# A change to a kernel

A Trainium2 kernel in Tile. Each change is traced through the code before it is run; then its result is given, and at the end why.

## The reference

~~~python
import numpy as np
import jax
import jax.numpy as jnp
def _softmax(x, axis=-1):
    return jax.nn.softmax(x, axis=axis)
def _gelu(x):
    return jax.nn.gelu(x, approximate=True)
def _silu(x):
    return jax.nn.silu(x)
def _sigmoid(x):
    return jax.nn.sigmoid(x)
def _layernorm(x, axis=-1, eps=1e-5):
    m = jnp.mean(x, axis=axis, keepdims=True)
    v = jnp.var(x, axis=axis, keepdims=True)
    return (x - m) / jnp.sqrt(v + eps)
def _scatter_add(tgt, idx, src, axis=0):
    return tgt.at[idx].add(src)
def _segment_sum(src, seg, n):
    return jax.ops.segment_sum(src, seg, n)
kernel_name = 'mk_rec_standalone_d1_rec_d1349f'
def setup_inputs(seed: int = 0):
    np.random.seed(seed)
    _w = jnp.asarray
    def _rec_inputs():
        import jax
        import jax.numpy as jnp
        _rk = jax.random.key(seed)
        r_inputs = 7.22013e-05 + 1.00017 * jax.random.normal(jax.random.fold_in(_rk, 1), (1024, 32, 128), jnp.float32)
        return r_inputs
    r_inputs = _rec_inputs()
    def _L0_rec_setup():
        import jax, jax.numpy as jnp
        import numpy as np
        import itertools
        FIELD_SIZE = 32
        EMBED_SIZE = 128
        _pairs = np.array(list(itertools.combinations(range(FIELD_SIZE), 2)), dtype=np.int32)
        I_IDX = jnp.asarray(_pairs[:, 0])
        J_IDX = jnp.asarray(_pairs[:, 1])
        key = jax.random.key(seed)
        k1, k2 = jax.random.split(key)
        B = 2048
        P = FIELD_SIZE * (FIELD_SIZE - 1) // 2
        inputs = jax.random.normal(k1, (B, FIELD_SIZE, EMBED_SIZE), dtype=jnp.float32)
        W = jax.random.normal(k2, (P, EMBED_SIZE, EMBED_SIZE), dtype=jnp.float32) * (1.0 / np.sqrt(EMBED_SIZE))
        return {'inputs': inputs, 'W': W}
    _L0_rec_all = _L0_rec_setup()
    _L0_rec_in = {k: v for k, v in _L0_rec_all.items() if k in ('W', )}
    del _L0_rec_all
    return {
        "r_inputs": r_inputs,
        "L0_rec_W": _L0_rec_in["W"],
    }
def reference(r_inputs, L0_rec_W):
    import jax
    import jax.numpy as jnp
    def _L0_rec_ref(inputs, W):
        import jax, jax.numpy as jnp
        import numpy as np
        import itertools
        FIELD_SIZE = 32
        EMBED_SIZE = 128
        _pairs = np.array(list(itertools.combinations(range(FIELD_SIZE), 2)), dtype=np.int32)
        I_IDX = jnp.asarray(_pairs[:, 0])
        J_IDX = jnp.asarray(_pairs[:, 1])
        v_i = inputs[:, I_IDX, :]
        v_j = inputs[:, J_IDX, :]
        transformed = jnp.einsum('bpd,ped->bpe', v_i, W)
        return transformed * v_j
    y = _L0_rec_ref(r_inputs, L0_rec_W)
    return y
~~~

## The kernel

This version passes the check below.

~~~python
from contextlib import ExitStack
import concourse.bass as bass
import concourse.tile as tile
from concourse import mybir
from concourse._compat import with_exitstack
F32 = mybir.dt.float32
F32R = mybir.dt.float32r
ALU = mybir.AluOpType
P = 128
NF = 32
NQ = NF * (NF - 1) // 2
BT = 1024
HB = 512
WC = 4
EPS = 2.0**-12
NATIVE = 5
LAG = 3
def _pairs():
    return [(i, j) for i in range(NF - 2, -1, -1) for j in range(i + 1, NF)]
@with_exitstack
def kernel_body(
    ctx: ExitStack,
    tc: tile.TileContext,
    xt: bass.AP,
    wt: bass.AP,
    out: bass.AP,
):
    nc = tc.nc
    pairs = _pairs()
    nchunk = NQ // WC
    xpool = ctx.enter_context(tc.tile_pool(name="x", bufs=1))
    spool = ctx.enter_context(tc.tile_pool(name="xs", bufs=2))
    rpool = ctx.enter_context(tc.tile_pool(name="wr", bufs=4))
    wpool = ctx.enter_context(tc.tile_pool(name="ws", bufs=3))
    tpool = ctx.enter_context(tc.tile_pool(name="tmp", bufs=2))
    opool = ctx.enter_context(tc.tile_pool(name="o", bufs=6))
    ppool = ctx.enter_context(tc.tile_pool(name="ps", bufs=8, space=bass.MemoryType.PSUM))
    x_sb = {}
    def load_x(f, pieces=1, eng=None):
        x_sb[f] = xpool.tile([P, BT], F32, tag=f"x{f}", name=f"x_{f}")
        s = BT // pieces
        for k in range(pieces):
            (eng or nc.sync).dma_start(out=x_sb[f][:, k * s : (k + 1) * s], in_=xt[:, f, k * s : (k + 1) * s])
    w_raw = {}
    def load_w(c, splits=(0, WC)):
        w_raw[c] = rpool.tile([P, WC, P], F32, tag="w", name=f"w_{c}")
        for a, b in zip(splits, splits[1:]):
            nc.sync.dma_start(out=w_raw[c][:, a:b, :], in_=wt[:, c * WC + a : c * WC + b, :])
    w_s = {}
    def split_w(c):
        raw = w_raw[c].rearrange("p q e -> p (q e)")
        h, l, d = [wpool.tile([P, WC * P], F32R, tag=t, name=f"{t}_{c}") for t in ("wh", "wl", "wd")]
        hs = tpool.tile([P, WC * P], F32, tag="t", name=f"whs_{c}")
        nc.scalar.mul(h, raw, 1.0 - 2.0**-13)
        nc.gpsimd.tensor_tensor(l, raw, h.bitcast(F32), ALU.subtract)
        nc.gpsimd.tensor_scalar(hs, h.bitcast(F32), EPS, 1.0, ALU.mult, ALU.mult)
        nc.gpsimd.tensor_tensor(d, l.bitcast(F32), hs, ALU.subtract)
        w_s[c] = (h, l, d)
    x_s = {}
    def split_x(f):
        h, l, d = [spool.tile([P, BT], F32R, tag=t, name=f"{t}_{f}") for t in ("xh", "xl", "xd")]
        for a in range(0, BT, HB):
            s = slice(a, a + HB)
            ls = tpool.tile([P, HB], F32, tag="t", name=f"xls_{f}_{a}")
            nc.scalar.mul(h[:, s], x_sb[f][:, s], 1.0 - 2.0**-13)
            nc.gpsimd.tensor_tensor(ls, x_sb[f][:, s], h[:, s].bitcast(F32), ALU.subtract)
            nc.gpsimd.tensor_scalar(l[:, s], ls, 1.0 / EPS, 1.0, ALU.mult, ALU.mult)
            nc.gpsimd.tensor_tensor(d[:, s], h[:, s].bitcast(F32), l[:, s].bitcast(F32), ALU.subtract)
        x_s[f] = (h, l, d)
    nq0 = NATIVE * (NATIVE + 1) // 2
    c0 = nq0 // WC
    load_w(0, (0, 1, WC))
    load_x(NF - 2, 2, nc.scalar)
    load_x(NF - 1, 2, nc.scalar)
    load_x(NF - 3)
    load_w(1)
    for f in (NF - 4, NF - 5):
        load_x(f)
    load_w(2)
    po, ots = {}, {}
    ctx.enter_context(tc.manual_schedule())
    def first(u):
        q, h = divmod(u, 2)
        i, c = pairs[q][0], q // WC
        r = slice(q % WC * P, (q % WC + 1) * P)
        s = slice(h * HB, (h + 1) * HB)
        po[u] = ppool.tile([P, HB], F32, tag="po", name=f"po_{u}")
        if q < nq0:
            nc.tensor.matmul(po[u], w_raw[c][:, q % WC, :], x_sb[i][:, s], start=True, stop=True)
        else:
            for t in (0, 1):
                nc.tensor.matmul(po[u], w_s[c][t][:, r], x_s[i][t][:, s], start=t == 0, stop=t == 1)
            nc.scalar.mul(po[u], po[u], 1.0 + EPS)
    def second(u):
        q, h = divmod(u, 2)
        i, j = pairs[q]
        r = slice(q % WC * P, (q % WC + 1) * P)
        s = slice(h * HB, (h + 1) * HB)
        if q >= nq0:
            nc.tensor.matmul(
                po[u], w_s[q // WC][2][:, r], x_s[i][2][:, s], start=False, stop=True, skip_group_check=True
            )
        if h == 0:
            ots[q] = opool.tile([P, BT], F32, tag="ot", name=f"ot_{q}")
        nc.vector.tensor_tensor(ots[q][:, s], po.pop(u), x_sb[j][:, s], ALU.mult)
        if q >= NQ - 2:
            nc.sync.dma_start(out=out[q, :, s], in_=ots[q][:, s])
        elif h == 1:
            nc.sync.dma_start(out=out[q], in_=ots[q])
    for u in range(2 * NQ + LAG):
        if u < 2 * NQ:
            q = u // 2
            i, j = pairs[q]
            c = q // WC
            if u % (2 * WC) == 0:
                if c + 3 < nchunk:
                    load_w(c + 3)
                for k in [c + 2] if c > 0 else [0, 1, 2]:
                    if c0 <= k < nchunk:
                        split_w(k)
            if u % 2 == 0 and j == i + 1:
                f = i - 4 if i < NF - 2 else NF - 6
                if f >= 0:
                    load_x(f)
                if 0 <= i - 1 < NF - 1 - NATIVE:
                    split_x(i - 1)
            first(u)
        if u >= LAG:
            second(u - LAG)
def kernel(**inputs):
    import numpy as _np
    import concourse.bacc as _bacc
    from concourse.bass_utils import run_bass_kernel_spmd as _run
    perm = _np.array([i * (2 * NF - 1 - i) // 2 + j - i - 1 for i, j in _pairs()])
    x = _np.asarray(inputs["r_inputs"])
    w = _np.asarray(inputs["L0_rec_W"])
    xt = _np.ascontiguousarray(x.transpose(2, 1, 0))
    wt = _np.ascontiguousarray(w[perm].transpose(2, 0, 1))
    nc = _bacc.Bacc("TRN2", target_bir_lowering=False, num_devices=1)
    arrays, args = {}, []
    for name, a in (("xt", xt), ("wt", wt)):
        arrays[f"in_{name}_dram"] = a
        args.append(nc.dram_tensor(f"in_{name}_dram", a.shape, mybir.dt.from_np(a.dtype), kind="ExternalInput").ap())
    args.append(nc.dram_tensor("out_0_dram", (NQ, P, BT), F32, kind="ExternalOutput").ap())
    with tile.TileContext(nc) as tc:
        kernel_body(tc, *args)
    r = _run(nc, [arrays], core_ids=[0])
    got = r.results[0]["out_0_dram"]
    y = _np.empty((BT, NQ, P), _np.float32)
    y[:, perm, :] = got.transpose(2, 0, 1)
    return y
~~~

## The check

Each version is built for the chip and then run in the instruction-level simulator with its race detector on. The run must end, and the outputs must be finite and agree with the reference within bounds. A version can fail by a data race, a semaphore race, a deadlock, NaN or inf, wrong values, a read of memory that it has not written, or a refusal by the build. The simulator fills memory that was never written with NaN and refuses most reads of bytes that still belong to an earlier tile. Tile gives a tile its slot at its first write; tiles of one tag take their slots in the order in which the code first writes them, while other ready work may be reordered; a deadlock over slots is found when the kernel is built.

## Change 1, to the kernel above

~~~diff
--- before.py
+++ after.py
@@ -14,7 +14,9 @@
 WC = 4
 EPS = 2.0**-12
 NATIVE = 5
-LAG = 3
+LAG = 2
+WLEAD = 4
+XLEAD = 3
 def _pairs():
     return [(i, j) for i in range(NF - 2, -1, -1) for j in range(i + 1, NF)]
 @with_exitstack
@@ -30,11 +32,11 @@
     nchunk = NQ // WC
     xpool = ctx.enter_context(tc.tile_pool(name="x", bufs=1))
     spool = ctx.enter_context(tc.tile_pool(name="xs", bufs=2))
-    rpool = ctx.enter_context(tc.tile_pool(name="wr", bufs=4))
+    rpool = ctx.enter_context(tc.tile_pool(name="wr", bufs=5))
     wpool = ctx.enter_context(tc.tile_pool(name="ws", bufs=3))
     tpool = ctx.enter_context(tc.tile_pool(name="tmp", bufs=2))
-    opool = ctx.enter_context(tc.tile_pool(name="o", bufs=6))
-    ppool = ctx.enter_context(tc.tile_pool(name="ps", bufs=8, space=bass.MemoryType.PSUM))
+    opool = ctx.enter_context(tc.tile_pool(name="o", bufs=5))
+    ppool = ctx.enter_context(tc.tile_pool(name="ps", bufs=4, space=bass.MemoryType.PSUM))
     x_sb = {}
     def load_x(f, pieces=1, eng=None):
         x_sb[f] = xpool.tile([P, BT], F32, tag=f"x{f}", name=f"x_{f}")
@@ -57,40 +59,50 @@
         nc.gpsimd.tensor_tensor(d, l.bitcast(F32), hs, ALU.subtract)
         w_s[c] = (h, l, d)
     x_s = {}
-    def split_x(f):
-        h, l, d = [spool.tile([P, BT], F32R, tag=t, name=f"{t}_{f}") for t in ("xh", "xl", "xd")]
-        for a in range(0, BT, HB):
-            s = slice(a, a + HB)
-            ls = tpool.tile([P, HB], F32, tag="t", name=f"xls_{f}_{a}")
-            nc.scalar.mul(h[:, s], x_sb[f][:, s], 1.0 - 2.0**-13)
-            nc.gpsimd.tensor_tensor(ls, x_sb[f][:, s], h[:, s].bitcast(F32), ALU.subtract)
-            nc.gpsimd.tensor_scalar(l[:, s], ls, 1.0 / EPS, 1.0, ALU.mult, ALU.mult)
-            nc.gpsimd.tensor_tensor(d[:, s], h[:, s].bitcast(F32), l[:, s].bitcast(F32), ALU.subtract)
-        x_s[f] = (h, l, d)
+    def split_x(f, a):
+        if a == 0:
+            x_s[f] = [spool.tile([P, BT], F32R, tag=t, name=f"{t}_{f}") for t in ("xh", "xl", "xd")]
+        s = slice(a, a + HB)
+        h, l, d = [t[:, s] for t in x_s[f]]
+        ls = tpool.tile([P, HB], F32, tag="t", name=f"xls_{f}_{a}")
+        nc.scalar.mul(h, x_sb[f][:, s], 1.0 - 2.0**-13)
+        nc.gpsimd.tensor_tensor(ls, x_sb[f][:, s], h.bitcast(F32), ALU.subtract)
+        nc.gpsimd.tensor_scalar(l, ls, 1.0 / EPS, 1.0, ALU.mult, ALU.mult)
+        nc.gpsimd.tensor_tensor(d, h.bitcast(F32), l.bitcast(F32), ALU.subtract)
     nq0 = NATIVE * (NATIVE + 1) // 2
     c0 = nq0 // WC
+    first_q = {i: q for q, (i, j) in reversed(list(enumerate(pairs)))}
+    todo = []
+    for c in range(c0, nchunk):
+        todo.append(((c - 2) * WC + 1, max(c * WC, nq0), lambda c=c: split_w(c)))
+    for i in range(NF - 2 - NATIVE, -1, -1):
+        for a in range(0, BT, HB):
+            todo.append((first_q[i + 1] + 1 if i < NF - 3 - NATIVE else 2, first_q[i], lambda i=i, a=a: split_x(i, a)))
+    todo.sort(key=lambda t: t[1])
     load_w(0, (0, 1, WC))
     load_x(NF - 2, 2, nc.scalar)
     load_x(NF - 1, 2, nc.scalar)
     load_x(NF - 3)
     load_w(1)
-    for f in (NF - 4, NF - 5):
+    for f in range(NF - 4, NF - 4 - XLEAD, -1):
         load_x(f)
-    load_w(2)
+    for c in range(2, WLEAD):
+        load_w(c)
+    ctx.enter_context(tc.manual_schedule())
     po, ots = {}, {}
-    ctx.enter_context(tc.manual_schedule())
     def first(u):
         q, h = divmod(u, 2)
         i, c = pairs[q][0], q // WC
         r = slice(q % WC * P, (q % WC + 1) * P)
         s = slice(h * HB, (h + 1) * HB)
-        po[u] = ppool.tile([P, HB], F32, tag="po", name=f"po_{u}")
+        if h == 0:
+            po[q] = ppool.tile([P, BT], F32, tag="po", name=f"po_{q}")
         if q < nq0:
-            nc.tensor.matmul(po[u], w_raw[c][:, q % WC, :], x_sb[i][:, s], start=True, stop=True)
+            nc.tensor.matmul(po[q][:, s], w_raw[c][:, q % WC, :], x_sb[i][:, s], start=True, stop=True)
         else:
             for t in (0, 1):
-                nc.tensor.matmul(po[u], w_s[c][t][:, r], x_s[i][t][:, s], start=t == 0, stop=t == 1)
-            nc.scalar.mul(po[u], po[u], 1.0 + EPS)
+                nc.tensor.matmul(po[q][:, s], w_s[c][t][:, r], x_s[i][t][:, s], start=t == 0, stop=t == 1)
+            nc.scalar.mul(po[q][:, s], po[q][:, s], 1.0 + EPS)
     def second(u):
         q, h = divmod(u, 2)
         i, j = pairs[q]
@@ -98,35 +110,33 @@
         s = slice(h * HB, (h + 1) * HB)
         if q >= nq0:
             nc.tensor.matmul(
-                po[u], w_s[q // WC][2][:, r], x_s[i][2][:, s], start=False, stop=True, skip_group_check=True
+                po[q][:, s], w_s[q // WC][2][:, r], x_s[i][2][:, s], start=False, stop=True, skip_group_check=True
             )
         if h == 0:
             ots[q] = opool.tile([P, BT], F32, tag="ot", name=f"ot_{q}")
-        nc.vector.tensor_tensor(ots[q][:, s], po.pop(u), x_sb[j][:, s], ALU.mult)
         if q >= NQ - 2:
+            nc.vector.tensor_tensor(ots[q][:, s], po[q][:, s], x_sb[j][:, s], ALU.mult)
             nc.sync.dma_start(out=out[q, :, s], in_=ots[q][:, s])
         elif h == 1:
+            nc.vector.tensor_tensor(ots[q], po.pop(q), x_sb[j], ALU.mult)
             nc.sync.dma_start(out=out[q], in_=ots[q])
     for u in range(2 * NQ + LAG):
+        q = u // 2
+        if u % (2 * WC) == 0 and q // WC + WLEAD < nchunk:
+            load_w(q // WC + WLEAD)
         if u < 2 * NQ:
-            q = u // 2
             i, j = pairs[q]
-            c = q // WC
-            if u % (2 * WC) == 0:
-                if c + 3 < nchunk:
-                    load_w(c + 3)
-                for k in [c + 2] if c > 0 else [0, 1, 2]:
-                    if c0 <= k < nchunk:
-                        split_w(k)
-            if u % 2 == 0 and j == i + 1:
-                f = i - 4 if i < NF - 2 else NF - 6
-                if f >= 0:
-                    load_x(f)
-                if 0 <= i - 1 < NF - 1 - NATIVE:
-                    split_x(i - 1)
+            if u % 2 == 0 and j == i + 1 and 0 <= i - 2 - XLEAD:
+                load_x(i - 2 - XLEAD)
             first(u)
         if u >= LAG:
             second(u - LAG)
+        if u % 2 == 1:
+            ready = [t for t in todo if t[0] <= q]
+            if ready:
+                ready[0][2]()
+                todo.remove(ready[0])
+    assert not todo
 def kernel(**inputs):
     import numpy as _np
     import concourse.bacc as _bacc
~~~

### Trace

1. Hunks in order.
 - Constants: `LAG` goes from 3 to 2, with new `WLEAD = 4`, `XLEAD = 3`.
 - Pools: `wr` 4 to 5, `o` 6 to 5, `ps` 8 to 4, and the tile in `ps` becomes [128, 1024].
 - `split_x(f, a)` handles one 512-column half per call.
 - `todo` holds (earliest q, deadline, call) triples sorted by deadline.
 - Preloads: x down to 26, and w 0 to 3.
 - `first` and `second` index `po[q][:, s]`. One vector multiply covers both halves, except for the last two pairs.
 - Loop: loads move to lead distances, and one ready split is issued after each odd `u`.

2. SBUF bytes per partition:
 - x: 32 tags × 4096 = 131072.
 - xs: 3 × 2 × 4096 = 24576.
 - wr: 5 × 2048 = 10240.
 - ws: 3 × 3 × 2048 = 18432.
 - tmp: 2 × 2048 = 4096.
 - o: 5 × 4096 = 20480.

 The sum is 208896. The Trainium skill's SBUF page gives about 208 KiB usable, which is 212992 bytes. Before the change, wr was 8192 and o was 24576, a total of 210944. The new total fits and is smaller.

3. PSUM: `ppool.tile([P, BT], F32...)` is 4096 bytes, or two banks. Four slots fill all eight banks. Each matmul writes `po[q][:, s]` with 512 fp32 values, so bank h of the slot, starting at byte 0 or 2048. No matmul crosses a bank.

4. Could `start=True` of one half wipe the other half's bits before the third matmul? At u=30 (q=15, h=0), two matmuls write bank A, then ScalarE scales A. At u=31 the start matmul writes bank B. At u=32, `second(30)` adds into A with `start=False`. The PSUM page says a first matmul clears only the bank that holds its output, and ScalarE writes leave the bits alone. A's bits are still set, so the addition is real.

5. Slot reuse in PSUM: `po[q]` is first written at u=2q and needs q-4 free. `second(2(q-4)+1)` was issued at u=2q-5, with the multiply that reads the tile. For q=19 (u=38), q=15's multiply came at u=33. The release precedes the claim in program order.

6. The wide multiply `tensor_tensor(ots[q], po.pop(q), x_sb[j], ALU.mult)` has one PSUM input and one SBUF input, all [128, 1024] fp32. It reads two banks at once. The advanced-details page states that trn2 allows one instruction to read several PSUM banks. It is issued at h=1, after the third matmuls of both halves: for q=15, `second(30)` at u=32, then `second(31)` at u=33. The half-0 contribution is therefore tracked as an earlier write of the same tile. Meanwhile TensorE and ScalarE work on q=16's banks, a different slot, so there is no same-bank contact between these two tiles, and within one tile Tile adds the order.

7. Does anything read `po` or `ots` under a missing key? `po[q]` is created at h=0 and popped at h=1. For q=494 and 495 nothing pops it, and both halves are multiplied and stored separately. `ots[q]` is created at h=0 in every case. At u=992 and 993, q=496, but `pairs[q]` and `first` sit under `u < 2 * NQ`. `load_w` is skipped, since 124+4 is not below 124. The tail is clean.

8. x loads. Preloaded: 30, 31, 29, 28, 27, 26. At the start of group i, `load_x(i - 5)` runs: i=30 loads 25 at q=0, i=29 loads 24 at q=1, i=28 loads 23 at q=3, and so on until i=5 loads 0. None is missing, and j is always above i.

9. w loads. Chunks 0 to 3 are preloaded. u=0 loads 4, filling five slots. u=8 loads 5 over chunk 0, whose native matmuls for q 0 to 3 are already issued. In general u=8c loads c+4, and a slot is free for it if c-1 has been read out. At c=4 that is chunk 3: native use q 12 to 14 is past, and `split_w(3)` must be past too, which the next step checks.

10. Does every split come before its first reader? `first_q[i]` is n(n-1)/2 with n=31-i, because the reversed enumeration leaves the smallest q: 25→15, 24→21, 23→28, 22→36, 0→465. Sorted start of `todo`: w3 (5,15), x25 twice (2,15), w4 (9,16), w5 (13,20), x24 twice (2,21), w6 (17,24), w7 (21,28), x23 twice (22,28). The condition `i < NF-3-NATIVE` is i<24, so 25 and 24 both get 2. By hand:
 - q2 x25 a=0; q3 x25 a=512; q4 x24 a=0; q5 w3; q6 x24 a=512.
 - q9 w4; q13 w5; q17 w6; q21 w7; q22 and q23 x23; q25 w8.
 - q29 w9; q30 and q31 x22; q33 w10; q37 w11.

 Each lands before its deadline. x24's raw data was loaded at q1.

11. Middle and end. Each chunk adds one job per four q, and each group of eight or more q adds two, against one slot per q. A w job has seven slots, from 4c-7 to 4c-1. An x job becomes ready one q into the preceding group. w123 has window 485 to 491, and x0 is ready at `first_q[1]+1` = 436 against 465. `todo` drains, so the assert holds. `todo.remove` matches its own tuple, as every lambda is distinct. Default arguments bind c, i and a.

12. Split slots. `split_w(c)` claims the slots of c-3, whose last reader is `second(8c-17)`. The earliest issue is at u=8c-13, after `second(8c-15)`. For w6: u=35, against w3's last `second(31)` at u=33. `split_x(23, 0)` at u=45 claims x25's slots, whose last reader `second(41)` came at u=43. The margin is positive for smaller i too: last reader 2·first_q[i+1]-1, with seconds issued through 2·first_q[i+1]+1.

13. Could waits form a cycle? Under the manual schedule every wait found (slot release, load, scale) points to an instruction written earlier. `ots` slots need the store of q-5, also earlier on the sync queue. The `t` tiles are read to completion inside each split call. There is no backward edge, so no deadlock shows.

14. New operands: `h, l, d = [t[:, s] for t in x_s[f]]` are slices, and `h.bitcast(F32)` equals the former `h[:, s].bitcast(F32)`. GpSimd touches only SBUF. The two halves write disjoint columns before any matmul of that group. Arithmetic per element is unchanged.

15. Weighing: no fault was found. The riskiest new access is the two-bank vector read of `po.pop(q)`. It is closed by its place after both `start=False` matmuls and by the four-slot, eight-bank layout. The second risk, a late split, is closed by the hand run of `todo`. The forecast is that the version should pass.

Verdict before the run: it passes the check (chance of passing: 93 in 100).

### Result

The version passed the check. It also gave the right result on a Trainium2 chip.

## Why change 1 passed

A near version deadlocked:

~~~text
DeadlockException: Deadlock detected!
Tile xh_23_268 (needed by I-272, InstActivation from kernel.py::68) is waiting for a slot of tag 'xh' of pool 'xs' (bufs=2); all of that tag's slots are held by xh_24_165, xh_25_122.
If the tiles on a line above must be live at the same time, raise bufs= for their tag or give some of them another tag.
  line 155, in kernel: with tile.TileContext(nc) as tc:
~~~

From that version to this one:

~~~diff
--- before.py
+++ after.py
@@ -75,8 +75,8 @@
     todo = []
     for c in range(c0, nchunk):
-        todo.append(((c - 2) * WC, max(c * WC, nq0), lambda c=c: split_w(c)))
+        todo.append(((c - 2) * WC + 1, max(c * WC, nq0), lambda c=c: split_w(c)))
     for i in range(NF - 2 - NATIVE, -1, -1):
         for a in range(0, BT, HB):
-            todo.append((first_q.get(i + 2, nq0) if i < NF - 3 - NATIVE else 2, first_q[i], lambda i=i, a=a: split_x(i, a)))
+            todo.append((first_q[i + 1] + 1 if i < NF - 3 - NATIVE else 2, first_q[i], lambda i=i, a=a: split_x(i, a)))
     todo.sort(key=lambda t: t[1])
     load_w(0, (0, 1, WC))
~~~

The easiest place to break was the handover of the `xs` slots. The pool has `bufs=2`, so `split_x(23, 0)` must take the slots of x25's three tiles. Their last reader is the third matmul of q=20, `second(41)`, issued at u=43; it reads `xd`, while the `xh` tile is last read by `first(41)` at u=41.

The threshold `first_q[i + 1] + 1` gives 22 for i=23. With w7 taken at q=21, x23 is split at u=45, after that reader. For every smaller i, the split likewise waits until the group two above has been read.

The near version used `first_q.get(i + 2, nq0)`, which is `first_q[25]` = 15. By hand, its job ran at q=15 (u=31), when only `second(29)` had been issued. Under `manual_schedule()`, `nc.scalar.mul(h, ...)` then waited for a slot whose remaining readers stood later in the program.

The message names this: I-272, an activation, needs `xh_23_268`, while `xh_24_165` and `xh_25_122` hold both slots. The rule comes from the message and the code: under `manual_schedule()`, a tile's first write must not precede the last use that frees its slot where that use depends on work written after that first write on the same engine.

The added `+ 1` for `split_w` was not what saved it. The old threshold puts w6 at u=33, after `second(31)` in the same trip.

The trace in hindsight. Step 12 decided it: `split_x(23, 0)` at u=45, against `second(41)` at u=43, is the exact pair that the near version reversed. Steps 10 and 11 support it with the job order and the windows. Recounted: 208896 bytes of SBUF, eight PSUM banks, w123 from 485 to 491, and x0 ready at 436 against 465. 

The result settles the build-time slot order of step 13 and the draining of `todo`. The chip run gave the right result with the two-bank read of step 6. No step rested on left-out lines.

To carry over. When work that fills a rotating tile is moved by a readiness threshold under a manual schedule, compare its earliest issue point with the issue of the last reader of the tile `bufs` generations back, counting the lag of that reader.
